# A change to a kernel

A Trainium2 kernel in Tile for eight cores. Each change is traced through the code before it is run; then its result is given, and at the end why.

## The inputs

From the reference program:

~~~python
kernel_name = 'mk_adaln_ffn_d1_seqx_r2_4e7306'
~~~

The reference program's inputs, by name, type and shape, before any split over the cores:

~~~text
x: bfloat16 [16, 512, 1024]
cond_1024: bfloat16 [16, 512]
L0_cond_W3: bfloat16 [512, 1024]
L0_cond_b3: bfloat16 [1024]
L0_cond_W2: bfloat16 [1024, 1024]
L0_cond_b2: bfloat16 [1024]
L0_ffn_W_base: bfloat16 [1024, 1024]
L0_ffn_b_base: bfloat16 [1024]
L0_ffn_A_s: bfloat16 [1024, 16]
L0_ffn_B_s: bfloat16 [16, 1024]
L0_ffn_A_r: bfloat16 [6, 1024, 16]
L0_ffn_B_r: bfloat16 [6, 16, 1024]
L0_ffn_W_router: bfloat16 [1024, 6]
L0_ffn_b_router: bfloat16 [6]
~~~

## The kernel

This version passes the check below.

~~~python
import concourse.bass as bass
from concourse import mybir
from concourse.libnrt import ArmIdentity, get_dma_mask_from_physical
from concourse.masks import make_identity
BF = mybir.dt.bfloat16
F32 = mybir.dt.float32
U32 = mybir.dt.uint32
ACT = mybir.ActivationFunctionType
ALU = mybir.AluOpType
AX = ("core_a", "core_b", "hbm")
N_ARMS = 128
EXPERTS, RANK, TOPK = 6, 16, 2
RALL = EXPERTS * RANK + RANK
HCOLS = RALL + 8
def input_shard_spec():
    return {"x": (AX, None, None), "cond_1024": (AX, None)}
def kernel(tc, ins, outs):
    nc = tc.nc
    out = outs[0]
    x = ins["x"]
    by_logical = {a.logical: a for a in (ArmIdentity(k, n=N_ARMS) for k in range(N_ARMS))}
    with (
        tc.sbuf_pool(name="const", bufs=1) as const,
        tc.sbuf_pool(name="big", bufs=4) as big,
        tc.sbuf_pool(name="work", bufs=2) as work,
        tc.psum_pool(name="acc", bufs=5) as accp,
        tc.psum_pool(name="tp", bufs=2) as tpp,
        tc.psum_pool(name="hp", bufs=1) as hpp,
    ):
        x_sb = [const.tile([128, 4, 4, 256], BF, name=f"x{b}") for b in range(2)]
        w2 = const.tile([128, 4, 2, 2, 512], BF, name="w2")
        wb = const.tile([128, 2, 4, 1024], BF, name="wb")
        a_sb = const.tile([128, 2, 4, HCOLS], BF, name="a_sb")
        b_sb = const.tile([RALL + 1, 1024], BF, name="b_sb")
        recv = const.tile([128, 8 * 7 * 1024], BF, name="recv")
        a_raw = const.tile([128, 2, EXPERTS + 1, 4 * RANK], BF, name="a_raw")
        r_raw = const.tile([128, 2, 4 * EXPERTS], BF, name="r_raw")
        identf = const.tile([128, 128], F32, name="identf")
        identb = const.tile([128, 128], BF, name="identb")
        condt = const.tile([128, 2, 4], BF, name="condt")
        b3t = const.tile([128, 4, 2], BF, name="b3t")
        b2b = const.tile([128, 2, 4], BF, name="b2b")
        b2t = const.tile([128, 2, 4], F32, name="b2t")
        brb = const.tile([128, 8], BF, name="brb")
        brt = const.tile([128, 8], F32, name="brt")
        iota = const.tile([128, 8], F32, name="iota")
        warm = const.tile([128, 512], BF, name="warm")
        qa = const.tile([128, 4, 2, 2], F32, name="qa")
        q512 = const.tile([128, 4, 2, 2], F32, name="q512")
        w3 = big.tile([128, 4, 4, 256], BF, name="w3", tag="big")
        xsrc = x.rearrange("b (t p) d -> b p t d", p=128)
        w2src = ins["L0_cond_W2"].rearrange("(j p r) f -> j p r f", p=128, r=2)
        w3src = ins["L0_cond_W3"].rearrange("(p k) d -> p k d", p=128)
        wbsrc = ins["L0_ffn_W_base"].rearrange("(h p m) n -> h p m n", p=128, m=4)
        arsrc = ins["L0_ffn_A_r"].rearrange("e (h p m) r -> h p e (m r)", p=128, m=4)
        assrc = ins["L0_ffn_A_s"].rearrange("(h p m) r -> p h (m r)", p=128, m=4)
        wrsrc = ins["L0_ffn_W_router"].rearrange("(h p m) e -> p h (m e)", p=128, m=4)
        def load_x(eng, b, j):
            eng.dma_start(x_sb[b][:, j], xsrc[b][:, :, 256 * j : 256 * j + 256])
        def load_w2(eng, j, h):
            eng.dma_start(w2[:, j, h], w2src[j][:, :, 512 * h : 512 * h + 512])
        def load_w3(eng, j):
            eng.dma_start(w3[:, j], w3src[:, :, 256 * j : 256 * j + 256])
        nc.scalar.dma_start(condt[:], ins["cond_1024"].rearrange("b (p k) -> p b k", p=128))
        nc.vector.memset(warm[:], 0.0)
        make_identity(nc, identf[:])
        nc.gpsimd.dma_start(b3t[:], ins["L0_cond_b3"].rearrange("(j p r) -> p j r", p=128, r=2))
        for j in range(4):
            load_x(nc.sync, 0, j)
            load_w3(nc.scalar if j < 2 else nc.sync, j)
            load_w2(nc.sync, j, 0)
        for j in range(4):
            load_w2(nc.sync, j, 1)
        nc.gpsimd.dma_start(b2b[:], ins["L0_cond_b2"].rearrange("(h p m) -> p h m", p=128, m=4))
        nc.vector.tensor_copy(identb[:], identf[:])
        nc.gpsimd.iota(iota[:], [[1, 8]], base=0, channel_multiplier=0, allow_small_or_imprecise_dtypes=True)
        nc.gpsimd.dma_start(
            brb[:, 0:EXPERTS], ins["L0_ffn_b_router"].rearrange("(o e) -> o e", o=1).to_broadcast([128, EXPERTS])
        )
        for h in range(2):
            nc.sync.dma_start(a_raw[:, h, 0:EXPERTS, :], arsrc[h])
        nc.sync.dma_start(a_raw[:, :, EXPERTS, :], assrc)
        nc.sync.dma_start(r_raw[:], wrsrc)
        nc.sync.dma_start(wb[:, 0], wbsrc[0])
        nc.sync.dma_start(wb[:, 1], wbsrc[1])
        nc.sync.dma_start(b_sb[0 : EXPERTS * RANK, :], ins["L0_ffn_B_r"].rearrange("e r n -> (e r) n"))
        nc.sync.dma_start(b_sb[EXPERTS * RANK : RALL, :], ins["L0_ffn_B_s"][:, :])
        nc.sync.dma_start(b_sb[RALL : RALL + 1, :], ins["L0_ffn_b_base"].rearrange("(o n) -> o n", o=1))
        for j in range(4):
            load_x(nc.sync, 1, j)
        nc.gpsimd.memset(a_sb[:, :, :, RALL + EXPERTS :], 0.0)
        for h in range(2):
            nc.gpsimd.tensor_copy(
                a_sb[:, h, :, 0:RALL].rearrange("p m (e r) -> p m e r", r=RANK),
                a_raw[:, h].rearrange("p e (m r) -> p m e r", r=RANK),
            )
        nc.gpsimd.tensor_copy(
            a_sb[:, :, :, RALL : RALL + EXPERTS], r_raw[:].rearrange("p h (m e) -> p h m e", e=EXPERTS)
        )
        nc.vector.tensor_copy(b2t[:], b2b[:])
        nc.vector.memset(brt[:], -3.0e38)
        nc.vector.tensor_copy(brt[:, 0:EXPERTS], brb[:, 0:EXPERTS])
        def q_embed(j):
            psq = hpp.tile([128, 2, 2], F32, name="psq", tag="ph")
            for r in range(2):
                for k in range(4):
                    nc.tensor.matmul(
                        psq[:, r, :], lhsT=w3[:, j, k, r : r + 255 : 2], rhs=condt[:, :, k], start=k == 0, stop=k == 3
                    )
            nc.vector.tensor_tensor(
                qa[:, j], psq[:], b3t[:, j].unsqueeze(2).to_broadcast([128, 2, 2]), ALU.add
            )
            nc.vector.tensor_scalar(qa[:, j], qa[:, j], 0.0, None, ALU.max)
            nc.vector.tensor_scalar(q512[:, j], qa[:, j], 512.0, None, ALU.mult)
        def transpose_x(b, j, xs):
            pst = tpp.tile([128, 512], F32, name="pst", tag="tp")
            for t in range(4):
                nc.tensor.transpose(
                    pst[:, 128 * t : 128 * t + 128], x_sb[b][:, j, t].bitcast(F32), identf[:]
                )
            view = pst[:].bitcast(BF).rearrange("p (n r) -> p r n", r=2)
            raw = work.tile([128, 2, 512], BF, name="raw", tag="raw")
            vs = work.tile([128, 2], F32, name="vs", tag="vs")
            for r in range(2):
                nc.scalar.activation(raw[:, r, :], view[:, r, :], ACT.Copy, accum_out=vs[:, r : r + 1])
            vq = work.tile([128, 2], F32, name="vq", tag="vq")
            nc.vector.tensor_tensor(vq[:], vs[:], qa[:, j, :, b], ALU.mult)
            for r in range(2):
                nc.vector.tensor_scalar(
                    xs[:, j, r, :], raw[:, r, :], q512[:, j, r, b : b + 1], vq[:, r : r + 1], ALU.mult, ALU.add
                )
        def s1_step(ps, xs, h, j, cols):
            n = cols.stop - cols.start
            for r in range(2):
                for m in range(4):
                    dst = ps[m * n // 512][:, m * n % 512 : m * n % 512 + n]
                    nc.tensor.matmul(
                        dst, lhsT=w2[:, j, h, r, m:512:4], rhs=xs[:, j, r, cols],
                        start=(j == 0 and r == 0 and m * n % 512 == 0),
                        stop=(j == 3 and r == 1 and (m + 1) * n % 512 == 0),
                    )
        def s1_evict(ps, yt, h, cols):
            n = cols.stop - cols.start
            for m in range(4):
                src = ps[m * n // 512][:, m * n % 512 : m * n % 512 + n]
                nc.scalar.activation(yt[:, h, m, cols], src, ACT.Relu, bias=b2t[:, h, m : m + 1])
        def s1_banks(n):
            return [accp.tile([128, 512], F32, name="s1", tag="acc") for _ in range(4 * n // 512)]
        def stage1_quarter(xs, yt, t):
            cols = slice(128 * t, 128 * t + 128)
            for h in range(2):
                ps = s1_banks(128)
                for j in range(4):
                    s1_step(ps, xs, h, j, cols)
                s1_evict(ps, yt, h, cols)
        def route(ph):
            lg = work.tile([128, 8], F32, name="lg", tag="lg")
            nc.vector.tensor_tensor(lg[:], ph[:, RALL : RALL + 8], brt[:], ALU.add)
            mx = work.tile([128, 8], F32, name="mx", tag="mx")
            nc.vector.max(mx[:], lg[:])
            nmx = work.tile([128, 1], F32, name="nmx", tag="nmx")
            nc.vector.tensor_scalar(nmx[:], mx[:, 0:1], -1.0, None, ALU.mult)
            ex = work.tile([128, 8], F32, name="ex", tag="ex")
            sm = work.tile([128, 1], F32, name="sm", tag="sm")
            nc.scalar.activation(ex[:], lg[:], ACT.Exp, bias=nmx[:], accum_out=sm[:])
            ix = work.tile([128, 8], U32, name="ix", tag="ix")
            nc.vector.max_index(ix[:], mx[:], lg[:])
            ixf = work.tile([128, 8], F32, name="ixf", tag="ixf")
            nc.vector.tensor_copy(ixf[:], ix[:])
            k0 = work.tile([128, 8], F32, name="k0", tag="k0")
            nc.vector.tensor_scalar(k0[:], iota[:], ixf[:, 0:1], None, ALU.is_equal)
            k1 = work.tile([128, 8], F32, name="k1", tag="k1")
            nc.vector.scalar_tensor_tensor(k1[:], iota[:], ixf[:, 1:2], k0[:], ALU.is_equal, ALU.add)
            rs = work.tile([128, 1], F32, name="rs", tag="rs")
            nc.vector.reciprocal(rs[:], sm[:])
            wt = work.tile([128, 8], F32, name="wt", tag="wt")
            nc.vector.scalar_tensor_tensor(wt[:], ex[:], rs[:], k1[:], ALU.mult, ALU.mult)
            hw = work.tile([128, RALL + 1], BF, name="hw", tag="hw")
            nc.vector.memset(hw[:, RALL : RALL + 1], 1.0)
            nc.vector.tensor_tensor(
                hw[:, 0 : EXPERTS * RANK].rearrange("p (e r) -> p e r", r=RANK),
                ph[:, 0 : EXPERTS * RANK].rearrange("p (e r) -> p e r", r=RANK),
                wt[:, 0:EXPERTS].unsqueeze(2).to_broadcast([128, EXPERTS, RANK]),
                ALU.mult,
            )
            nc.vector.tensor_copy(hw[:, EXPERTS * RANK : RALL], ph[:, EXPERTS * RANK : RALL])
            return hw
        def stage2(b, t, yt, last=False):
            tok = slice(128 * t, 128 * t + 128)
            ph = hpp.tile([128, HCOLS], F32, name="ph", tag="ph")
            for k in range(8):
                nc.tensor.matmul(
                    ph[:], lhsT=yt[:, k // 4, k % 4, tok], rhs=a_sb[:, k // 4, k % 4, :], start=k == 0, stop=k == 7
                )
            hw = route(ph)
            po = [accp.tile([128, 512], F32, name=f"po{n}", tag="acc") for n in range(2)]
            def main(n, ks):
                for k in ks:
                    nc.tensor.matmul(
                        po[n][:], lhsT=yt[:, k // 4, k % 4, tok], rhs=wb[:, k // 4, k % 4, 512 * n : 512 * n + 512],
                        start=k == 0, stop=False,
                    )
            def tail(n):
                nc.tensor.matmul(po[n][:], lhsT=hwt[:], rhs=b_sb[:, 512 * n : 512 * n + 512], start=False, stop=True)
                nc.vector.tensor_tensor(
                    ot[b][:, t, 512 * n : 512 * n + 512].rearrange("p (j d) -> p j d", d=256),
                    po[n][:].rearrange("p (j d) -> p j d", d=256),
                    x_sb[b][:, 2 * n : 2 * n + 2, t],
                    ALU.add,
                )
            main(0, range(8))
            main(1, range(3))
            pt = tpp.tile([RALL + 1, 128], BF, name="pt", tag="tp")
            nc.tensor.transpose(pt[:], hw[:], identb[:])
            hwt = work.tile([RALL + 1, 128], BF, name="hwt", tag="hwt")
            nc.scalar.copy(hwt[:], pt[:])
            if last:
                main(1, range(3, 5))
                tail(0)
                main(1, range(5, 8))
            else:
                main(1, range(3, 8))
                tail(0)
            tail(1)
        xs = [big.tile([128, 4, 2, 512], BF, name=f"xs{b}", tag="big") for b in range(2)]
        yt = [big.tile([128, 2, 4, 512], BF, name=f"yt{b}", tag="big") for b in range(2)]
        ot = [big.tile([128, 4, 1024], BF, name=f"ot{b}", tag="big") for b in range(2)]
        full = slice(0, 512)
        with tc.manual_schedule(engines={mybir.EngineType.PE}):
            wps = accp.tile([128, 512], F32, name="wps", tag="acc")
            for _ in range(10):
                nc.tensor.matmul(wps[:], lhsT=warm[:, 0:128], rhs=warm[:], start=True, stop=True)
            ps = s1_banks(512)
            q_embed(0)
            transpose_x(0, 0, xs[0])
            for j in range(4):
                if j < 3:
                    q_embed(j + 1)
                    transpose_x(0, j + 1, xs[0])
                s1_step(ps, xs[0], 0, j, full)
            s1_evict(ps, yt[0], 0, full)
            ps = s1_banks(512)
            for j in range(4):
                s1_step(ps, xs[0], 1, j, full)
            s1_evict(ps, yt[0], 1, full)
            stage2(0, 0, yt[0])
            for j in range(4):
                transpose_x(1, j, xs[1])
            stage2(0, 1, yt[0])
            stage1_quarter(xs[1], yt[1], 0)
            stage2(0, 2, yt[0])
            stage1_quarter(xs[1], yt[1], 1)
            stage2(0, 3, yt[0])
            stage2(1, 0, yt[1])
            stage1_quarter(xs[1], yt[1], 2)
            stage2(1, 1, yt[1])
            stage1_quarter(xs[1], yt[1], 3)
            stage2(1, 2, yt[1])
            stage2(1, 3, yt[1], last=True)
        oview = out.rearrange("(r b) (t p) d -> b t p r d", b=2, p=128)
        pieces = [(c, 0, 1024) for c in range(7)] + [(7, 0, 512), (7, 512, 512)]
        with tc.collective(replica_groups=[list(range(8))], shared_outs=[recv[:]], sems=len(pieces)) as cc:
            for arm in tc.SwitchCoreId([mybir.EngineType.Pool, mybir.EngineType.SP], n=N_ARMS):
                rank = arm.logical % 8
                base = arm.logical - rank
                dst = by_logical[base].pa
                if rank:
                    mask = get_dma_mask_from_physical(arm.pa.phys, dst.phys)
                    for sem, (c, c0, n) in zip(cc.sems, pieces):
                        at = 7 * 1024 * c + 7 * c0 + (rank - 1) * n
                        cc.remote_dma(
                            recv[:, at : at + n], ot[c // 4][:, c % 4, c0 : c0 + n], remote_sem=sem,
                            pid=dst.pnc, routing_id=dst.rid, dma_engine_mask=mask,
                        )
                else:
                    cc.wait_entry_barrier(synchronizes=[recv[:]])
                    inc = sum(
                        get_dma_mask_from_physical(by_logical[base + r].pa.phys, dst.phys).bit_count()
                        for r in range(1, 8)
                    )
                    landed = []
                    for sem, (c, c0, n) in zip(cc.sems, pieces):
                        at = 7 * 1024 * c + 7 * c0
                        landed.append(recv[:, at : at + 7 * n])
                        cc.wait_inc(sem, inc, acquire=[landed[-1]])
                    for got, (c, c0, n) in zip(landed, pieces):
                        to = oview[c // 4, c % 4][:, :, c0 : c0 + n]
                        nc.sync.dma_start(to[:, 0, :], ot[c // 4][:, c % 4, c0 : c0 + n])
                        nc.sync.dma_start(to[:, 1:8, :], got.rearrange("p (r n) -> p r n", n=n))
~~~

## The check

Each version is built for the chip and then run in the instruction-level simulator with its race detector on. The run must end, and the outputs must be finite and agree with the reference within bounds. A version can fail by a data race, a semaphore race, a deadlock, NaN or inf, wrong values, a read of memory that it has not written, or a refusal by the build. The simulator fills memory that was never written with NaN and refuses most reads of bytes that still belong to an earlier tile. Tile gives a tile its slot at its first write; tiles of one tag take their slots in the order in which the code first writes them, while other ready work may be reordered; a deadlock over slots is found when the kernel is built.

## Change 1, to the kernel above

~~~diff
--- before.py
+++ after.py
@@ -67,7 +67,7 @@
         nc.gpsimd.dma_start(b3t[:], ins["L0_cond_b3"].rearrange("(j p r) -> p j r", p=128, r=2))
         for j in range(4):
             load_x(nc.sync, 0, j)
-            load_w3(nc.scalar if j < 2 else nc.sync, j)
+            load_w3(nc.sync, j)
             load_w2(nc.sync, j, 0)
         for j in range(4):
             load_w2(nc.sync, j, 1)
@@ -112,22 +112,20 @@
             )
             nc.vector.tensor_scalar(qa[:, j], qa[:, j], 0.0, None, ALU.max)
             nc.vector.tensor_scalar(q512[:, j], qa[:, j], 512.0, None, ALU.mult)
-        def transpose_x(b, j, xs):
+        def transpose_x(b, j):
             pst = tpp.tile([128, 512], F32, name="pst", tag="tp")
             for t in range(4):
-                nc.tensor.transpose(
-                    pst[:, 128 * t : 128 * t + 128], x_sb[b][:, j, t].bitcast(F32), identf[:]
-                )
+                nc.tensor.transpose(pst[:, 128 * t : 128 * t + 128], x_sb[b][:, j, t].bitcast(F32), identf[:])
             view = pst[:].bitcast(BF).rearrange("p (n r) -> p r n", r=2)
-            raw = work.tile([128, 2, 512], BF, name="raw", tag="raw")
-            vs = work.tile([128, 2], F32, name="vs", tag="vs")
-            for r in range(2):
-                nc.scalar.activation(raw[:, r, :], view[:, r, :], ACT.Copy, accum_out=vs[:, r : r + 1])
-            vq = work.tile([128, 2], F32, name="vq", tag="vq")
-            nc.vector.tensor_tensor(vq[:], vs[:], qa[:, j, :, b], ALU.mult)
-            for r in range(2):
+            raw = [work.tile([128, 512], BF, name=f"raw{r}", tag=f"raw{r}") for r in range(2)]
+            vs = [work.tile([128, 1], F32, name=f"vs{r}", tag=f"vs{r}") for r in range(2)]
+            nc.scalar.activation(raw[0][:], view[:, 0, :], ACT.Copy, accum_out=vs[0][:])
+            nc.vector.tensor_scalar(raw[1][:], view[:, 1, :], 1.0, None, ALU.mult, ALU.add, accum_out=vs[1][:])
+            for r in (1, 0):
+                vq = work.tile([128, 1], F32, name=f"vq{r}", tag=f"vq{r}")
+                nc.vector.tensor_tensor(vq[:], vs[r][:], qa[:, j, r, b : b + 1], ALU.mult)
                 nc.vector.tensor_scalar(
-                    xs[:, j, r, :], raw[:, r, :], q512[:, j, r, b : b + 1], vq[:, r : r + 1], ALU.mult, ALU.add
+                    xs[b][:, j, r, :], raw[r][:], q512[:, j, r, b : b + 1], vq[:], ALU.mult, ALU.add
                 )
         def s1_step(ps, xs, h, j, cols):
             n = cols.stop - cols.start
@@ -143,16 +141,18 @@
             n = cols.stop - cols.start
             for m in range(4):
                 src = ps[m * n // 512][:, m * n % 512 : m * n % 512 + n]
-                nc.scalar.activation(yt[:, h, m, cols], src, ACT.Relu, bias=b2t[:, h, m : m + 1])
+                if m % 2:
+                    nc.vector.tensor_scalar(yt[:, h, m, cols], src, b2t[:, h, m : m + 1], 0.0, ALU.add, ALU.max)
+                else:
+                    nc.scalar.activation(yt[:, h, m, cols], src, ACT.Relu, bias=b2t[:, h, m : m + 1])
         def s1_banks(n):
             return [accp.tile([128, 512], F32, name="s1", tag="acc") for _ in range(4 * n // 512)]
-        def stage1_quarter(xs, yt, t):
+        def stage1_quarter(t, h):
             cols = slice(128 * t, 128 * t + 128)
-            for h in range(2):
-                ps = s1_banks(128)
-                for j in range(4):
-                    s1_step(ps, xs, h, j, cols)
-                s1_evict(ps, yt, h, cols)
+            ps = s1_banks(128)
+            for j in range(4):
+                s1_step(ps, xs[1], h, j, cols)
+            s1_evict(ps, yt[1], h, cols)
         def route(ph):
             lg = work.tile([128, 8], F32, name="lg", tag="lg")
             nc.vector.tensor_tensor(lg[:], ph[:, RALL : RALL + 8], brt[:], ALU.add)
@@ -185,80 +185,145 @@
             )
             nc.vector.tensor_copy(hw[:, EXPERTS * RANK : RALL], ph[:, EXPERTS * RANK : RALL])
             return hw
-        def stage2(b, t, yt, last=False):
-            tok = slice(128 * t, 128 * t + 128)
-            ph = hpp.tile([128, HCOLS], F32, name="ph", tag="ph")
-            for k in range(8):
-                nc.tensor.matmul(
-                    ph[:], lhsT=yt[:, k // 4, k % 4, tok], rhs=a_sb[:, k // 4, k % 4, :], start=k == 0, stop=k == 7
-                )
-            hw = route(ph)
-            po = [accp.tile([128, 512], F32, name=f"po{n}", tag="acc") for n in range(2)]
-            def main(n, ks):
+        class Chunk:
+            def __init__(self, c, segs=((0, 512), (512, 512))):
+                self.b, self.t, self.segs = c // 4, c % 4, segs
+                self.tok = slice(128 * self.t, 128 * self.t + 128)
+                self.ph, self.po = None, {}
+            def lhs(self, k):
+                return yt[self.b][:, k // 4, k % 4, self.tok]
+            def low(self, ks=range(8)):
+                if self.ph is None:
+                    self.ph = hpp.tile([128, HCOLS], F32, name="ph", tag="ph")
                 for k in ks:
                     nc.tensor.matmul(
-                        po[n][:], lhsT=yt[:, k // 4, k % 4, tok], rhs=wb[:, k // 4, k % 4, 512 * n : 512 * n + 512],
+                        self.ph[:], lhsT=self.lhs(k), rhs=a_sb[:, k // 4, k % 4, :], start=k == 0, stop=k == 7
+                    )
+                if ks[-1] == 7:
+                    self.hw = route(self.ph)
+            def main(self, i, ks=range(8)):
+                c0, n = self.segs[i]
+                if i not in self.po:
+                    self.po[i] = accp.tile([128, 512], F32, name="po", tag="acc")
+                for k in ks:
+                    nc.tensor.matmul(
+                        self.po[i][:, 0:n], lhsT=self.lhs(k), rhs=wb[:, k // 4, k % 4, c0 : c0 + n],
                         start=k == 0, stop=False,
                     )
-            def tail(n):
-                nc.tensor.matmul(po[n][:], lhsT=hwt[:], rhs=b_sb[:, 512 * n : 512 * n + 512], start=False, stop=True)
+            def turn(self):
+                pt = tpp.tile([RALL + 1, 128], BF, name="pt", tag="tp")
+                nc.tensor.transpose(pt[:], self.hw[:], identb[:])
+                self.hwt = work.tile([RALL + 1, 128], BF, name="hwt", tag="hwt")
+                nc.scalar.copy(self.hwt[:], pt[:])
+            def tail(self, i):
+                c0, n = self.segs[i]
+                po = self.po[i][:, 0:n]
+                nc.tensor.matmul(po, lhsT=self.hwt[:], rhs=b_sb[:, c0 : c0 + n], start=False, stop=True)
                 nc.vector.tensor_tensor(
-                    ot[b][:, t, 512 * n : 512 * n + 512].rearrange("p (j d) -> p j d", d=256),
-                    po[n][:].rearrange("p (j d) -> p j d", d=256),
-                    x_sb[b][:, 2 * n : 2 * n + 2, t],
+                    ot[self.b][:, self.t, c0 : c0 + n].rearrange("p (j d) -> p j d", d=256),
+                    po.rearrange("p (j d) -> p j d", d=256),
+                    x_sb[self.b][:, c0 // 256 : (c0 + n) // 256, self.t],
                     ALU.add,
                 )
-            main(0, range(8))
-            main(1, range(3))
-            pt = tpp.tile([RALL + 1, 128], BF, name="pt", tag="tp")
-            nc.tensor.transpose(pt[:], hw[:], identb[:])
-            hwt = work.tile([RALL + 1, 128], BF, name="hwt", tag="hwt")
-            nc.scalar.copy(hwt[:], pt[:])
-            if last:
-                main(1, range(3, 5))
-                tail(0)
-                main(1, range(5, 8))
-            else:
-                main(1, range(3, 8))
-                tail(0)
-            tail(1)
-        xs = [big.tile([128, 4, 2, 512], BF, name=f"xs{b}", tag="big") for b in range(2)]
-        yt = [big.tile([128, 2, 4, 512], BF, name=f"yt{b}", tag="big") for b in range(2)]
-        ot = [big.tile([128, 4, 1024], BF, name=f"ot{b}", tag="big") for b in range(2)]
+        xs, yt, ot = [], [], []
+        for b in range(2):
+            xs.append(big.tile([128, 4, 2, 512], BF, name=f"xs{b}", tag="big"))
+            yt.append(big.tile([128, 2, 4, 512], BF, name=f"yt{b}", tag="big"))
+        for b in range(2):
+            ot.append(big.tile([128, 4, 1024], BF, name=f"ot{b}", tag="big"))
         full = slice(0, 512)
+        lo, hi = range(4), range(4, 8)
+        third = ((0, 512), (512, 256), (768, 256))
+        c = [Chunk(i, third if i > 5 else ((0, 512), (512, 512))) for i in range(8)]
         with tc.manual_schedule(engines={mybir.EngineType.PE}):
             wps = accp.tile([128, 512], F32, name="wps", tag="acc")
-            for _ in range(10):
+            for _ in range(6):
                 nc.tensor.matmul(wps[:], lhsT=warm[:, 0:128], rhs=warm[:], start=True, stop=True)
             ps = s1_banks(512)
+            transpose_x(0, 0)
             q_embed(0)
-            transpose_x(0, 0, xs[0])
             for j in range(4):
                 if j < 3:
+                    transpose_x(0, j + 1)
                     q_embed(j + 1)
-                    transpose_x(0, j + 1, xs[0])
                 s1_step(ps, xs[0], 0, j, full)
             s1_evict(ps, yt[0], 0, full)
             ps = s1_banks(512)
             for j in range(4):
                 s1_step(ps, xs[0], 1, j, full)
             s1_evict(ps, yt[0], 1, full)
-            stage2(0, 0, yt[0])
-            for j in range(4):
-                transpose_x(1, j, xs[1])
-            stage2(0, 1, yt[0])
-            stage1_quarter(xs[1], yt[1], 0)
-            stage2(0, 2, yt[0])
-            stage1_quarter(xs[1], yt[1], 1)
-            stage2(0, 3, yt[0])
-            stage2(1, 0, yt[1])
-            stage1_quarter(xs[1], yt[1], 2)
-            stage2(1, 1, yt[1])
-            stage1_quarter(xs[1], yt[1], 3)
-            stage2(1, 2, yt[1])
-            stage2(1, 3, yt[1], last=True)
+            c[0].low(lo)
+            c[0].main(0, lo)
+            c[0].main(1, lo)
+            c[0].low(hi)
+            c[0].main(0, hi)
+            transpose_x(1, 0)
+            c[0].main(1, hi)
+            transpose_x(1, 1)
+            c[0].turn()
+            c[1].low()
+            c[0].tail(0)
+            c[0].tail(1)
+            c[1].main(0)
+            c[1].main(1, lo)
+            transpose_x(1, 2)
+            c[1].turn()
+            c[2].low()
+            c[1].main(1, hi)
+            c[1].tail(0)
+            c[1].tail(1)
+            transpose_x(1, 3)
+            c[2].main(0)
+            c[2].main(1, lo)
+            c[2].turn()
+            c[3].low()
+            c[2].main(1, hi)
+            c[2].tail(0)
+            c[2].tail(1)
+            c[3].main(0)
+            c[3].turn()
+            c[3].main(1)
+            c[3].tail(0)
+            c[3].tail(1)
+            stage1_quarter(0, 0)
+            stage1_quarter(0, 1)
+            stage1_quarter(1, 0)
+            c[4].low()
+            stage1_quarter(1, 1)
+            c[4].turn()
+            c[4].main(0)
+            c[4].tail(0)
+            c[5].low()
+            c[4].main(1)
+            c[4].tail(1)
+            c[5].turn()
+            stage1_quarter(2, 0)
+            c[5].main(0)
+            c[5].tail(0)
+            stage1_quarter(2, 1)
+            c[5].main(1)
+            c[5].tail(1)
+            c[6].low()
+            stage1_quarter(3, 0)
+            c[6].turn()
+            c[6].main(0)
+            c[6].tail(0)
+            c[6].main(1)
+            c[6].tail(1)
+            stage1_quarter(3, 1)
+            c[6].main(2)
+            c[6].tail(2)
+            c[7].low()
+            c[7].main(0)
+            c[7].main(1)
+            c[7].turn()
+            c[7].main(2, lo)
+            c[7].tail(0)
+            c[7].tail(1)
+            c[7].main(2, hi)
+            c[7].tail(2)
         oview = out.rearrange("(r b) (t p) d -> b t p r d", b=2, p=128)
-        pieces = [(c, 0, 1024) for c in range(7)] + [(7, 0, 512), (7, 512, 512)]
+        pieces = [(i, 0, 1024) for i in range(5)] + [(i, *seg) for i in (5, 6, 7) for seg in c[i].segs]
         with tc.collective(replica_groups=[list(range(8))], shared_outs=[recv[:]], sems=len(pieces)) as cc:
             for arm in tc.SwitchCoreId([mybir.EngineType.Pool, mybir.EngineType.SP], n=N_ARMS):
                 rank = arm.logical % 8
@@ -266,10 +331,10 @@
                 dst = by_logical[base].pa
                 if rank:
                     mask = get_dma_mask_from_physical(arm.pa.phys, dst.phys)
-                    for sem, (c, c0, n) in zip(cc.sems, pieces):
-                        at = 7 * 1024 * c + 7 * c0 + (rank - 1) * n
+                    for sem, (i, c0, n) in zip(cc.sems, pieces):
+                        at = 7 * 1024 * i + 7 * c0 + (rank - 1) * n
                         cc.remote_dma(
-                            recv[:, at : at + n], ot[c // 4][:, c % 4, c0 : c0 + n], remote_sem=sem,
+                            recv[:, at : at + n], ot[i // 4][:, i % 4, c0 : c0 + n], remote_sem=sem,
                             pid=dst.pnc, routing_id=dst.rid, dma_engine_mask=mask,
                         )
                 else:
@@ -279,11 +344,11 @@
                         for r in range(1, 8)
                     )
                     landed = []
-                    for sem, (c, c0, n) in zip(cc.sems, pieces):
-                        at = 7 * 1024 * c + 7 * c0
+                    for sem, (i, c0, n) in zip(cc.sems, pieces):
+                        at = 7 * 1024 * i + 7 * c0
                         landed.append(recv[:, at : at + 7 * n])
                         cc.wait_inc(sem, inc, acquire=[landed[-1]])
-                    for got, (c, c0, n) in zip(landed, pieces):
-                        to = oview[c // 4, c % 4][:, :, c0 : c0 + n]
-                        nc.sync.dma_start(to[:, 0, :], ot[c // 4][:, c % 4, c0 : c0 + n])
+                    for got, (i, c0, n) in zip(landed, pieces):
+                        to = oview[i // 4, i % 4][:, :, c0 : c0 + n]
+                        nc.sync.dma_start(to[:, 0, :], ot[i // 4][:, i % 4, c0 : c0 + n])
                         nc.sync.dma_start(to[:, 1:8, :], got.rearrange("p (r n) -> p r n", n=n))
~~~

### Trace

1. The hunks, in order.
- Loads: all four `load_w3` now go on `nc.sync`.
- `transpose_x(b, j)`: `raw`, `vs` and `vq` split per `r`. The `r=1` copy moves to VectorE with `accum_out`. It reads `qa` and `q512` and writes `xs[b]`.
- `s1_evict`: odd `m` moves to VectorE. `stage1_quarter(t, h)` handles one half.
- `stage2` becomes `Chunk`, with `low`, `main`, `turn` and `tail`; tags `ph`, `acc`, `tp`, `hwt`.
- `xs`, `yt` and `ot` stay lists on tag `big`, now filled by `append`.
- The PE order is rewritten: 6 warm matmuls, `transpose_x(0, 0)` then `q_embed(0)`, and interleaved chunks.
- `pieces`: chunks 5, 6 and 7 are split, which changes semaphores and `recv` offsets.

2. Loads. `w3[:, j]` is still written by a traced DMA before the first `q_embed`. Only the queue changes, and each DMA completion carries its own wait to the reader. This closes.

3. The split copy in `transpose_x`. `pst` is one PSUM bank: 512 F32 is 2 KiB. ScalarE reads `view[:, 0, :]` while VectorE reads `view[:, 1, :]`. Could they collide? The Trainium skill (PSUM — Partial Sum Buffer) says that even two reads of one bank and quadrant by these engines raise an error. Both instructions access the one tile `pst`, and Tile serializes any pair of two engines on one bank of a tensor, so the second waits for the first.
   Reads from PSUM may be bf16 at a 2-byte offset. The output `raw[1]` is bf16 in SBUF, and `vs[1]` is F32, so the accumulation is not low precision. The multiply by 1.0 is exact and the accumulation op is `ALU.add`. Operands are legal.

4. Who writes `qa[:, j]` and `q512[:, j]` before `transpose_x(b, j)` reads them? The reading lines are
   `nc.vector.tensor_tensor(vq[:], vs[r][:], qa[:, j, r, b : b + 1], ALU.mult)` and the following `tensor_scalar` with `q512[:, j, r, b : b + 1]`. The only writers are three VectorE lines in `q_embed(j)`: the add into `qa[:, j]`, the max in place, and the multiply into `q512[:, j]`. No memset of either tile exists in the setup.
   Old order: `q_embed(0)`, `transpose_x(0, 0, ...)`, then `q_embed(j + 1)` before `transpose_x(0, j + 1, ...)`. Writer came first each time.
   New order, first trip: `transpose_x(0, 0)` is traced and then `q_embed(0)`. In it `r=1` reads `qa[:, 0, 1, 0:1]`, and nothing has written `qa`.
   Trip `j=0`: `transpose_x(0, 1)` reads `qa[:, 1]`, then `q_embed(1)` writes it. Trip `j=2`: `transpose_x(0, 3)` reads `qa[:, 3]`, then `q_embed(3)` writes it. At `j=3` neither is called. All four columns are read before their write.

5. Can the scheduler repair that order? Dependencies come from the access history in traced order. A read followed by a write of the same bytes becomes a write-after-read edge: `q_embed(0)` must wait for the read, so the writer is held behind the reader. `manual_schedule` names only PE, and VectorE work may be reordered only where independent; these instructions are not. Nor does any PE line help, since `qa` is written by VectorE. `qa` also takes its slot at its first write, and its first access is now a read. The read therefore meets memory that was never written, on every schedule.

6. `big`, 4 slots. First writes: `w3`, `xs0`, `yt0`, `xs1` (at `transpose_x(1, 0)`), `ot0` (at `c[0].tail(0)`), `yt1`, `ot1`. `ot0` takes `w3`'s slot, whose last reader is `q_embed(3)`. `yt1` takes `xs0`'s, last read by stage 1 with `h=1`. `ot1` at `c[4].tail(0)` takes `yt0`'s, last read in `c[3].main(1)`. No cycle.

7. PSUM: 5 + 2 + 1 = 8 banks. `wps` plus four `s1` banks fill `acc`; the second four wait on `wps` and the evictions, all of which depend only on earlier matmuls. Chunk 0 opens two banks. In the middle, `c[2]` opens its banks after both `c[1]` tails are issued. At the end `c[7]` holds three, while `c[6]`'s drain without needing it. `ph` for `c[1].low()` waits for chunk 0's `route` reads, which need no later PE work. `tp` slots free through ScalarE and VectorE reads. This closes too.

8. `s1_evict` with `n=128`: all four `m` share one bank and alternate engines. The same per-bank serialization orders them. `ALU.add` then `ALU.max` with 0.0 equals Relu with bias. `start` is set only for `j == 0, r == 0, m == 0`, one clear for the bank, and disjoint columns follow by overwrite.

9. `Chunk`. `low(lo)` ends with `ks[-1] == 3`, so `route` is not run; `low(hi)` ends with 7 and runs it. Each `turn` follows its own `low`. `hwt` has two slots, and `c[0]`'s tails precede `c[1].turn()`. For segment `(512, 256)` the slice of `x_sb` is `2:3` and for `(768, 256)` it is `3:4`; both match `po` with `d=256`.

10. `pieces`: 5 + 2 + 3 + 3 = 13 with 13 semaphores. For chunk 7 at `c0=768`, `at` is 50176 + 5376 = 55552, and seven blocks of 256 end at 57344, the width of `recv`. Earlier, `c0=512` ends at 50176 + 3584 + 1792 = 55552, adjoining without overlap. Sender and receiver use one list.

11. Weighing. The pools, banks, segments and semaphores hold. The `qa` and `q512` reads of step 4 precede every write, and step 5 shows the dependency edges fix that wrong order. This is met at the first `transpose_x`, certain on every schedule, before any output exists. NaN would be its consequence if the unwritten bytes were let through, but the fault itself is a read of never-written memory. The forecast is a failure by such a read.

Verdict before the run: it reads memory that it has not written, or goes out of bounds (chance of passing: 3 in 100).

### Result

The version read memory that it had not written, or went out of bounds.

~~~text
concourse.bass_interp.WorkerFailure: Worker process crashed during simulation: 1 (exit code 1), 2 (exit code 1), 3 (exit code 1), 4 (exit code 1), 5 (exit code 1), 6 (exit code 1), 7 (exit code 1), 8 (exit code 1)
Worker 1 raised RuntimeError: Attempt to read data for sbuf tensor qa_131 (id: 25) accessed memory that's uninitialized
(The other workers' errors are in this exception's `raised`, and on stderr.)
~~~

## Trying a fix

Step 4 of the trace found this fault: `qa_131` in worker 1's message is `qa`, read in `transpose_x(0, 0)` before `q_embed(0)` writes it. The same slip stands at `j + 1`. Each embed call must precede its transpose call, so both pairs are swapped.

~~~diff
--- before.py
+++ after.py
@@ -241,10 +241,10 @@
                 nc.tensor.matmul(wps[:], lhsT=warm[:, 0:128], rhs=warm[:], start=True, stop=True)
             ps = s1_banks(512)
+            q_embed(0)
             transpose_x(0, 0)
-            q_embed(0)
             for j in range(4):
                 if j < 3:
+                    q_embed(j + 1)
                     transpose_x(0, j + 1)
-                    q_embed(j + 1)
                 s1_step(ps, xs[0], 0, j, full)
             s1_evict(ps, yt[0], 0, full)
~~~

Every `qa` and `q512` column is then written before batch 0 reads it, and batch 1 comes later. No tile is added: `psq` still has its one `ph` slot, freed by the VectorE add, and `pst` keeps two `tp` slots. The first fault stopped the run early, so a second one in the chunk order, the 13 pieces or the VectorE `accum_out` could still show. The slots and offsets recount cleanly, so a pass is likely. Chance of passing: 91 in 100.

The patched version passed the check.

The run confirms the cause and bears out the rest of the change as built; the patched version was not run on a chip. The patch cures the fault but gives up the new order of the batch 0 `transpose_x` and `q_embed` calls on TensorE. "Each embed call must precede its transpose call" is too strong: only the `vq` product and the scaling read `qa` or `q512`. Moving those VectorE lines behind `q_embed(j)` would also do. No run tested either swap alone.

## Why change 1 failed

The rule comes from the message: a VectorE read of SBUF bytes never written is refused. Dependencies follow the traced order, so a write traced after a read is held behind it. Before the change, `q_embed(0)` and each `q_embed(j + 1)` came before the matching `transpose_x`. Batch 1 was never affected, since all four `q_embed` calls precede `transpose_x(1, 0)`.

On a chip (not run) the kernel would be harmed too. By the code, `xs[0]` would be scaled and shifted by whatever SBUF held, and stage 1 of batch 0 would consume it.

The trace in hindsight. The forecast was right. Step 4 decided it, by finding that `q_embed` is the only writer of `qa` and `q512` and running the new call order. Step 5 showed that Tile's edges fix the wrong order instead of repairing it. Recounted: 5 + 2 + 3 + 3 = 13 pieces, 50176 + 5376 = 55552, plus 1792 gives 57344, the width of `recv`; PSUM is 5 + 2 + 1 = 8 banks.

The patched version keeps the split copy, the alternating evictions, the chunk order and the pieces, and passes. This settles for the check the doubts closed in steps 3 and 6 to 10, while the bank sharing on a chip rests on Tile's serialization.

To carry over. When a change moves a helper call ahead of other code, list every tile that the moved helper reads on all engines and confirm that its writer is still traced before the lines that read it.
